# A change to a kernel

A Trainium2 kernel in Tile for eight cores. Each change is traced through the code before it is run; then its result is given, and at the end why.

## The inputs

From the reference program:

~~~python
kernel_name = 'mk_decoder_postln_d1_seqx_r8_91e4fd'
~~~

The reference program's inputs, by name, type and shape, before any split over the cores:

~~~text
x: bfloat16 [64, 64, 256]
ctx_2048: bfloat16 [64, 64, 256]
L0_attn_W_Q: bfloat16 [16, 256, 16]
L0_attn_W_K: bfloat16 [16, 256, 16]
L0_attn_W_V: bfloat16 [16, 256, 16]
L0_attn_W_G: bfloat16 [256, 256]
L0_attn_W_O: bfloat16 [256, 256]
L0_attn_gn_weight: bfloat16 [256]
L0_attn_gn_bias: bfloat16 [256]
L0_xattn_Wq: bfloat16 [256, 256]
L0_xattn_Wk: bfloat16 [64, 256]
L0_xattn_Wv: bfloat16 [64, 256]
L0_xattn_Wfc: bfloat16 [256, 256]
L0_xattn_bfc: bfloat16 [256]
L0_ffn_w1: bfloat16 [1024, 256]
L0_ffn_b1: bfloat16 [1024]
L0_ffn_w2: bfloat16 [256, 1024]
L0_ffn_b2: bfloat16 [256]
~~~

## The kernel

This version passes the check below.

~~~python
from contextlib import ExitStack
import ml_dtypes
import numpy as np
from concourse import bass, mybir
from concourse.libnrt import PhysicalAddress
from concourse.replica_groups import get_dma_mask_from_physical, logical_to_physical_core_id
BF = mybir.dt.bfloat16
FP = mybir.dt.float32
ALU = mybir.AluOpType
ACT = mybir.ActivationFunctionType
AX = mybir.AxisListType
ET = mybir.EngineType
SHIFT = 20.0
CORES = ("core_a", "core_b", "hbm")
def input_shard_spec():
    return {
        "x": (CORES, None, None),
        "ctx_2048": (CORES, None, None),
        "L0_ffn_w1": (CORES, None),
        "L0_ffn_w2": (None, CORES),
    }
def _tables():
    S, d, nh = 64, 16, 16
    half = d // 2
    f = np.float64
    xscale = (np.arange(0, d, 2, dtype=f) + 0.4 * d) / (1.4 * d)
    pos = np.arange(S, dtype=f)
    scale = xscale[None, :] ** (pos[:, None] / 64)
    inv = 1.0 / 10000.0 ** (np.arange(half, dtype=f) / half)
    sinu = pos[:, None] * inv[None, :]
    sin, cos = np.sin(sinu), np.cos(sinu)
    gam = 1.0 - np.exp(np.linspace(np.log(1.0 / 32), np.log(1.0 / 64), nh))
    sgn = np.where(np.arange(d) % 2 == 0, -1.0, 1.0)
    dup = lambda t: np.repeat(t, 2, axis=-1)
    out = np.zeros((128, 4, 2, S))
    for c in range(2):
        for nl in range(8):
            n = c * 8 + nl
            rows = slice(nl * 16, nl * 16 + 16)
            gq = (gam[n] ** pos)[:, None]
            gk = (gam[n] ** (-pos))[:, None]
            out[rows, 0, c] = (dup(cos * scale) * gq).T
            out[rows, 1, c] = (dup(sin * scale) * gq * sgn).T
            out[rows, 2, c] = (dup(cos / scale) * gk).T
            out[rows, 3, c] = (dup(sin / scale) * gk * sgn).T
    return out.reshape(128, 512)
def _consts():
    p = np.arange(128)
    ident = np.eye(128)
    blk = (p[:, None] // 16 == p[None, :] // 16) / 16.0
    causal = (np.arange(64)[None, :] >= (p % 64)[:, None]).astype(float)
    par = (p[:, None] // 16) % 2 == np.arange(2)[None, :]
    quad = (p[:, None] // 8) % 4 == np.arange(4)[None, :]
    pad = np.zeros((128, 2))
    cen = (np.eye(256) - 1.0 / 256).reshape(128, 512)
    return np.concatenate([ident, blk, causal, par, quad, pad, _tables(), cen], axis=1).astype(ml_dtypes.bfloat16)
C_HEAD = 328
C_TAB = 840
C_END = 1352
ORDER = """
msk_::0:0 xt0::0:0 xte0:A:0:0 rl0::0:0 xt1::1:0 rr1:G:0:0 xte1:D:0:0 xpkc0::2:0 rr0:A:0:0 xmkc0::0:0 rl1::0:0
xpks0::3:0 xpkc1::0:0 g0::1:0 ga0::0:0 xmks0::0:0 g1::2:0 ga1::0:0 kka0:G:0:0 xpqs0::3:0 xpqc0::1:0 tbl::0:0
kzm0:G:0:0 kv::2:0 xmkc1::0:0 wvp::0:0 xpks1::0:0 kve:A:0:0 xmqs0::0:0 xpqs1::3:0 xmqc0::0:0 ct1::1:0 s_00::0:0
wvs::0:0 wfr:A:0:0 xmks1::0:0 vt::2:0 s_01::1:0 xmqs1::0:0 vte::0:0 m00::0:0 ct0::0:0 v0::3:0 cte1:A:0:0
xpqc1::2:0 kvd:G:0:0 kka1:G:0:0 cte0:A:0:0 ve0:A:0:0 v1::1:0 ve1:A:0:0 kxp0::0:0 m01::0:0 kzm1:G:0:0 y0::3:0
ysq0::0:0 xmqc1::0:0 s_11::0:0 kxp1::2:0 wop::0:0 kxe0:A:0:0 s_10::1:0 gn0::1:0 m11::0:0 wos1:G:0:0 kxe1:A:0:0
vxp::0:0 gnl0::0:0 oa0::2:0 m10::0:0 y1::1:0 yga0::0:0 gya0::0:0 wos0:G:0:0 vb_::3:0 vbe::0:0 vxe:A:0:0
ysq1::0:0 ob0::0:0 gn1::0:0 ab_::0:0 oa1::3:0 yga1::0:0 lsq01::0:0 lv01::1:0 gnl1::0:0 gya1::0:0 wxp::0:0
ll01::0:0 wxe:D:0:0 ob1::0:0 wfp::1:0 lsq11::0:0 kzp0::0:0 lx01::0:0 xq0::0:0 cc1::0:0 kzp1::0:0 x1ba0::0:0
lv11::2:0 xqe0:D:0:0 t1::0:0 ll11::0:0 xs11::0:0 t2::0:0 wfe:D:0:0 lx11::0:0 t3::0:0 xe_11::0:0 xs01::1:0
t40::0:0 xe_01::0:0 t41::0:0 xq1::2:0 xs00::0:0 xe_00::0:0 x1ba1::0:0 xs10::1:0 xqe1:D:0:0 xe_10::0:0 t5::1:0
xs21::0:0 xe_21::0:0 xv0::3:0 xs20::1:0 t6:D:0:0 xr0::0:0 xv1::0:0 xe_20::0:0 xr1::0:0 fa0::0:0 xs31::0:0
xo0::2:0 xs30::1:0 fb0::1:0 xoe0:D:0:0 xe_31::0:0 xv2::3:0 fc0::0:0 xe_30::0:0 cc2::0:0 xf0::0:0 exo::0:0
xv3::2:0 xr2::0:0 cond0::1:0 lsq02::0:0 lv02::1:0 xr3::0:0 xo1::3:0 fa1::0:0 ll02::0:0 xoe1:D:0:0 fb1::2:0
fc1::0:0 lx02::0:0 xf1::1:0 cond1::3:0 lsq12::0:0 lv12::3:0 ll12::0:0 tbg::0:0 fu02::2:0 fu00::0:0 lx12::0:0
fg00::0:0 fu01::3:0 fg01::0:0 fg02::0:0 fu10::1:0 fu03::0:0 fd00::0:0 fd01::0:0 fd02::0:0 fg03::0:0 x2ba0::0:0
x2ba1::0:0 fg10::0:0 fd03::0:0 ba01::0:0 fu11::3:0 fg11::0:0 fu12::2:0 fu13::0:0 ba00::0:0 fd10::1:0 bp_01::0:0
bn01::0:0 bp_00::0:0 bn00::0:0 ex0::0:0 fg12::0:0 fe10::1:0 fe11::0:0 fg13::0:0 fd11::0:0 fe12::0:0 fe13::0:0
fd12::0:0 tbl3::0:0 ba11::0:0 fd13::0:0 bl1::0:0 ba10::0:0 bn11::0:0 bl0::0:0 bn10::0:0 ex1::0:0
"""
def kernel(tc, ins, outs):
    nc = tc.nc
    V, A, G, PE = nc.vector, nc.scalar, nc.gpsimd, nc.tensor
    groups = [list(range(8))]
    cdram = nc.inline_tensor(_consts(), name="ktab")
    out = outs[0]
    with (
        tc.sbuf_pool(name="sb", bufs=1) as sb,
        tc.psum_pool(name="psc", bufs=1) as psc,
        tc.psum_pool(name="pmm", bufs=1) as pmm,
        tc.manual_schedule(engines={ET.PE, ET.Activation, ET.DVE, ET.Pool, ET.SP}),
    ):
        cur = ["", 0, 0]
        def mm(shape, dt=FP):
            t = pmm.tile(shape, dt, name="mmt", tag=f"mm{cur[1]}")
            if cur[2]:
                flat = t[:].rearrange("p a b -> p (a b)") if len(shape) == 3 else t[:]
                for _ in range(cur[2]):
                    PE.matmul(flat, wz[:, 0:128], wz[:], start=True, stop=True)
            return t
        def sc():
            t = psc.tile([128, 2, 512], FP, name="sct", tag=f"sc{cur[1]}")
            for _ in range(cur[2]):
                PE.matmul(t[:, 0, :], wz[:, 0:128], wz[:], start=True, stop=True)
            return t
        def T(name, shape, dt=BF):
            return sb.tile(shape, dt, name=name)
        def rows2(key):
            return ins[key][:, :].rearrange("(c p) e -> p c e", p=128)
        def heads_src(name):
            return ins["L0_attn_" + name][:, :, :].rearrange("n (p c) d -> p n (c d)", c=2)
        xn = T("xn", [128, 4, 256])
        con = T("con", [128, C_END])
        w1n = T("w1n", [128, 256])
        w2n = T("w2n", [128, 2, 128])
        wk = T("wk", [128, 16, 2, 16])
        wq = T("wq", [128, 16, 2, 16])
        wv = T("wv", [128, 16, 2, 16])
        wg = T("wg", [128, 2, 256])
        cn = T("cn", [128, 4, 256])
        wkv = T("wkv", [128, 256])
        wo = T("wo", [128, 2, 256])
        wxq = T("wxq", [128, 2, 256])
        wfc = T("wfc", [128, 2, 256])
        vrow = T("vrow", [16, 128])
        xsrc = ins["x"][:, :, :].rearrange("b s h -> (b s) h").rearrange("(t p) h -> p t h", p=128)
        flat = "p n c d -> p n (c d)"
        nc.sync.dma_start(out=xn[:, 0:2, :], in_=xsrc[:, 0:2, :])
        nc.scalar.dma_start(out=con[:, 0:C_HEAD], in_=cdram[:, 0:C_HEAD])
        nc.sync.dma_start(out=xn[:, 2:4, :], in_=xsrc[:, 2:4, :])
        A.preload_act_table_set("silu_and_others")
        nc.scalar.dma_start(out=wk[:].rearrange(flat), in_=heads_src("W_K"))
        G.dma_start(out=w1n[:], in_=ins["L0_ffn_w1"][:, :])
        nc.sync.dma_start(out=con[:, C_HEAD:C_TAB], in_=cdram[:, C_HEAD:C_TAB])
        nc.sync.dma_start(out=wq[:].rearrange(flat), in_=heads_src("W_Q"))
        G.dma_start(out=w2n[:], in_=rows2("L0_ffn_w2"))
        nc.sync.dma_start(out=wg[:], in_=ins["L0_attn_W_G"][:, :].rearrange("(p c) e -> p c e", c=2))
        nc.sync.dma_start(out=wv[:].rearrange(flat), in_=heads_src("W_V"))
        nc.sync.dma_start(out=cn[:], in_=ins["ctx_2048"][:, :, :].rearrange("b s h -> (b s) h").rearrange("(t p) h -> p t h", p=128))
        nc.sync.dma_start(out=wkv[0:64, :], in_=ins["L0_xattn_Wk"][:, :])
        nc.sync.dma_start(out=wkv[64:128, :], in_=ins["L0_xattn_Wv"][:, :])
        nc.sync.dma_start(out=con[:, C_TAB:C_END], in_=cdram[:, C_TAB:C_END])
        nc.sync.dma_start(out=wo[:], in_=rows2("L0_attn_W_O"))
        nc.sync.dma_start(out=wxq[:], in_=rows2("L0_xattn_Wq"))
        nc.sync.dma_start(out=wfc[:], in_=ins["L0_xattn_Wfc"][:, :].rearrange("(p c) e -> p c e", c=2))
        for key, lo, n in (("L0_ffn_b1", 0, 8), ("L0_attn_gn_weight", 8, 2), ("L0_attn_gn_bias", 10, 2), ("L0_xattn_bfc", 12, 2), ("L0_ffn_b2", 14, 2)):
            G.dma_start(out=vrow[lo:lo + n, :], in_=ins[key][:].rearrange("(c p) -> c p", p=128))
        ident = con[:, 0:128]
        blk = con[:, 128:256]
        causal = con[:, 256:320]
        tab = con[:, C_HEAD:C_TAB].rearrange("p (k c s) -> p k c s", k=4, c=2)
        cen = con[:, C_TAB:C_END].rearrange("p (c e) -> p c e", c=2)
        wz = T("wz", [128, 512])
        V.memset(wz[:], 0.0)
        ones = T("ones", [128, 128])
        V.memset(ones[:], 1.0 / 256)
        onec = T("onec", [128, 1])
        V.memset(onec[:], 1.0)
        onef = T("onef", [128, 128], FP)
        V.memset(onef[:], 1.0)
        onerow = T("onerow", [1, 128])
        V.memset(onerow[:], 1.0)
        eps = T("eps", [128, 1], FP)
        V.memset(eps[:], 1e-5)
        shf = T("shf", [128, 1], FP)
        V.memset(shf[:], -SHIFT)
        mhalf = T("mhalf", [128, 1], FP)
        V.memset(mhalf[:], -0.5)
        onesb = T("onesb", [128, 128])
        V.memset(onesb[:], 1.0)
        vb = T("vb", [128, 8, 8, 32])
        V.memset(vb[:], 0.0)
        vx = T("vx", [128, 8, 8, 2, 9])
        V.memset(vx[:], 0.0)
        for j in range(2):
            V.memset(vx[64 * j:64 * j + 64, :, :, j, 8:9], 1.0)
        wps = mm([128, 512])
        for _ in range(6):
            PE.matmul(wps[:], wz[:, 0:128], wz[:], start=True, stop=True)
        msk = T("msk", [128, 6], FP)
        par, quad = msk[:, 0:2], msk[:, 2:6]
        ab = T("ab", [128, 2], FP)
        aball = T("aball", [128, 8, 2], FP)
        xT = T("xT", [128, 2, 512])
        cT = T("cT", [128, 2, 512])
        kz = T("kz", [128, 2, 8, 2, 64])
        qc = T("qc", [128, 2, 512])
        qs = T("qs", [128, 2, 512])
        kc = T("kc", [128, 2, 512])
        ks = T("ks", [128, 2, 512])
        kk = T("kk", [128, 2, 512])
        gate = T("gate", [128, 2, 512])
        ret = T("ret", [128, 2, 4, 8, 64])
        gy = T("gy", [128, 2, 512])
        yg = T("yg", [128, 2, 512])
        x1T = T("x1T", [128, 2, 512])
        x1b = T("x1b", [128, 2, 512])
        x2T = T("x2T", [128, 2, 512])
        sq = T("sq", [128, 3, 2, 512])
        rs = T("rs", [128, 3, 2, 512], FP)
        rb = T("rb", [128, 3, 2, 512])
        wvc = T("wvc", [128, 2, 256])
        wow = T("wow", [128, 2, 256])
        wob = T("wob", [128, 2, 256])
        wkvT = T("wkvT", [128, 2, 128])
        wkd = T("wkd", [128, 2, 8, 4, 8])
        wxqT = T("wxqT", [128, 2, 256])
        wfcT = T("wfcT", [128, 2, 256])
        kx = T("kx", [128, 2, 512])
        kzx = T("kzx", [128, 2, 8, 4, 64])
        vecf = T("vecf", [128, 16], FP)
        bfcc = T("bfcc", [128, 2], FP)
        def HS(hf):
            return slice(hf * 256, hf * 256 + 256)
        P = {}
        atoms = {}
        def at(fn, *args):
            atoms[fn.__name__ + "".join(str(a) for a in args)] = lambda: fn(*args)
        def cp(dst, src):
            (V.tensor_copy if cur[0] == "D" else A.copy)(dst, src)
        def proj(w, src, hf):
            ps = mm([128, 2, 256])
            for co in range(2):
                for c in range(2):
                    PE.matmul(ps[:, co, :], w[:, c, co * 128:(co + 1) * 128], src[:, c, HS(hf)], start=(c == 0), stop=(c == 1))
            return ps
        def transp4(src, hf, strided):
            ps = mm([128, 2, 256], BF)
            for tt in range(2):
                s = src[:, 2 * hf + tt, :]
                s = s.rearrange("p (m c) -> p c m", c=2) if strided else s.rearrange("p (c m) -> p c m", c=2)
                for c in range(2):
                    PE.transpose(ps[:, c, tt * 128:(tt + 1) * 128], s[:, c, :], ident)
            return ps
        def msk_():
            V.tensor_copy(msk[:], con[:, 320:326])
        def xt(hf):
            P["xt", hf] = transp4(xn, hf, True)
        def xte(hf):
            cp(xT[:, :, HS(hf)], P["xt", hf][:])
        wkk, wkr, wqq, wqr = (T(n, [128, 2, 256]) for n in ("wkk", "wkr", "wqq", "wqr"))
        def rl(k):
            t, w = ((wkk, wk), (wqq, wq))[k]
            V.tensor_copy(t[:].rearrange("p c (n d) -> p n c d", d=16), w[:])
        def rr(k):
            t, w = ((wkr, wk), (wqr, wq))[k]
            for c in range(2):
                (G.tensor_copy if cur[0] == "G" else A.copy)(
                    t[:, c, :].rearrange("p (n m two) -> p n m two", m=8, two=2),
                    w[:, :, c, :].rearrange("p n (m two) -> p n m two", two=2)[:, :, :, ::-1],
                )
        XP = {"kc": (kc, wkk, 2), "ks": (ks, wkr, 3), "qc": (qc, wqq, 0), "qs": (qs, wqr, 1)}
        def xp(k, hf):
            P[k, hf] = proj(XP[k][1], xT, hf)
        def tabm(k, dst, src, hf):
            V.tensor_tensor(
                dst.rearrange("p c (b s) -> p c b s", s=64),
                src.rearrange("p c (b s) -> p c b s", s=64),
                tab[:, k, :, :].unsqueeze(2).broadcast_to([128, 2, 4, 64]),
                ALU.mult,
            )
        def xm(k, hf):
            tabm(XP[k][2], XP[k][0][:, :, HS(hf)], P[k, hf][:], hf)
        xev = T("xev", [128, 4, 2, 256])
        def xe(k, hf):
            A.copy(xev[:, XP[k][2], :, :], P[k, hf][:])
        def xm2(k, hf):
            tabm(XP[k][2], XP[k][0][:, :, HS(hf)], xev[:, XP[k][2], :, :], hf)
        def kka(hf):
            (G if cur[0] == "G" else V).tensor_tensor(kk[:, :, HS(hf)], kc[:, :, HS(hf)], ks[:, :, HS(hf)], ALU.add)
        def kzm(hf):
            for v in range(2):
                args = (kz[:, :, hf * 4:hf * 4 + 4, v, :], kk[:, :, HS(hf)].rearrange("p c (b s) -> p c b s", s=64), par[:, v:v + 1])
                if cur[0] == "G":
                    G.tensor_scalar(*args, 1.0, ALU.mult, ALU.mult)
                else:
                    V.tensor_scalar(*args, None, ALU.mult)
        def g(hf):
            P["g", hf] = proj(wg, xT, hf)
        def ga(hf):
            A.activation(gate[:, :, HS(hf)], P["g", hf][:], ACT.Silu)
        def tbl():
            P["tab"] = "e"
            A.preload_act_table_set("natural_log_exp_and_others")
        def wvp():
            vm = T("vm", [128, 32], FP)
            V.tensor_reduce(out=vm[:], in_=wv[:].rearrange("p n c d -> p (n c) d"), axis=AX.X, op=ALU.add)
            vm2 = T("vm2", [128, 16, 2])
            V.tensor_scalar(vm2[:].rearrange("p n c -> p (n c)"), vm[:], 1.0 / 16, None, ALU.mult)
            P["vm2"] = vm2
        def wvs():
            G.tensor_tensor(
                wvc[:].rearrange("p c (n d) -> p n c d", d=16), wv[:],
                P["vm2"][:].unsqueeze(3).broadcast_to([128, 16, 2, 16]), ALU.subtract)
        def v(hf):
            pV = mm([128, 4, 128])
            P["v", hf] = pV
            for b in range(4):
                for c in range(2):
                    for u in range(2):
                        PE.matmul(
                            pV[64 * u:64 * u + 64, b, :],
                            xT[:, c, hf * 256 + b * 64:hf * 256 + b * 64 + 64],
                            wvc[:, c, :].rearrange("p (q two d) -> p q two d", two=2, d=16)[:, :, u, :],
                            start=(c == 0), stop=(c == 1),
                        )
        def ve(hf):
            pV = P["v", hf]
            for u in range(2):
                cp(vb[64 * u:64 * u + 64, hf * 4:hf * 4 + 4, :, 16 * u:16 * u + 16], pV[64 * u:64 * u + 64, :, :].rearrange("p b (q d) -> p b q d", d=16))
        def s_(hf, rp):
            ps = sc()
            P["s", hf, rp] = ps
            for b in range(4):
                for c in range(2):
                    tok = slice(hf * 256 + b * 64, hf * 256 + b * 64 + 64)
                    for i, q in enumerate((qc, qs)):
                        for r in (2 * rp, 2 * rp + 1):
                            rows = slice(32 * r, 32 * r + 32)
                            o = ps[:, r % 2, (b * 2 + c) * 64:(b * 2 + c) * 64 + 64]
                            lw = kz[rows, c, hf * 4 + b, :, :].rearrange("p a k -> p (a k)")
                            PE.matmul(o, lw, q[rows, c, tok], start=(i == 0), stop=(i == 1), tile_position=(32 * r, 0))
        def m(hf, rp):
            V.tensor_tensor(
                ret[:, hf, 2 * rp:2 * rp + 2, :, :].rearrange("p r k s -> p (r k) s"),
                P["s", hf, rp][:].rearrange("p r (k s) -> p (r k) s", s=64),
                causal.unsqueeze(1).broadcast_to([128, 16, 64]),
                ALU.mult,
            )
        def y(hf):
            pY = mm([128, 2, 256])
            P["y", hf] = pY
            for rp in range(2):
                for c in range(2):
                    for b in range(4):
                        for r in (2 * rp, 2 * rp + 1):
                            PE.matmul(pY[32 * r:32 * r + 32, c, b * 64:b * 64 + 64], vb[:, hf * 4 + b, c * 4 + r, :], ret[:, hf, r, b * 2 + c, :], start=True, stop=True, tile_position=(0, 32 * r))
        def ysq(hf):
            A.activation(sq[:, 0, :, HS(hf)], P["y", hf][:], ACT.Square)
        def yga(hf):
            V.tensor_tensor(yg[:, :, HS(hf)], P["y", hf][:], gate[:, :, HS(hf)], ALU.mult)
        def gn(hf):
            pv = mm([128, 2, 256])
            P["gn", hf] = pv
            for c in range(2):
                PE.matmul(pv[:, c, :], blk, sq[:, 0, c, HS(hf)], start=True, stop=True)
        def gnl(hf):
            hs = HS(hf)
            A.activation(rs[:, 0, :, hs], P["gn", hf][:], ACT.Ln, bias=eps[:])
            A.activation(rb[:, 0, :, hs], rs[:, 0, :, hs], ACT.Exp, scale=-0.5)
        def gya(hf):
            hs = HS(hf)
            V.tensor_tensor(gy[:, :, hs], yg[:, :, hs], rb[:, 0, :, hs], ALU.mult)
        vecb = T("vecb", [128, 16])
        def vt():
            pt = mm([128, 16], BF)
            P["vt"] = pt
            PE.transpose(pt[:], vrow[:], ident[0:16, 0:16])
        def vte():
            A.copy(vecb[:], P["vt"][:])
            A.copy(vecf[:], vecb[:])
        def vb_():
            pb = mm([128, 1])
            P["vb"] = pb
            for c in range(2):
                PE.matmul(pb[:], ones[:], vecb[:, 12 + c:13 + c], start=(c == 0), stop=(c == 1))
        def vbe():
            V.tensor_tensor(bfcc[:], vecf[:, 12:14], P["vb"][:].broadcast_to([128, 2]), ALU.subtract)
        def wop():
            om = T("om", [128, 2], FP)
            V.tensor_reduce(out=om[:], in_=wo[:], axis=AX.X, op=ALU.add)
            om2 = T("om2", [128, 2], FP)
            V.tensor_scalar(om2[:], om[:], 1.0 / 256, None, ALU.mult)
            P["om2"] = om2
            nb = T("nb", [128, 4], FP)
            P["nb"] = nb
            V.scalar_tensor_tensor(nb[:].rearrange("p (k c) -> p k c", k=2), om[:].unsqueeze(1).broadcast_to([128, 2, 2]), -1.0 / 256, vecf[:, 8:12].rearrange("p (k c) -> p k c", k=2), ALU.mult, ALU.mult)
        def wos(k):
            om2 = P["om2"]
            for c in range(2):
                t = (wow, wob)[k]
                j = 8 + 2 * k + c
                if cur[0] == "G":
                    G.tensor_scalar(t[:, c, :], wo[:, c, :], vecf[:, j:j + 1], P["nb"][:, 2 * k + c:2 * k + c + 1], ALU.mult, ALU.add)
                    continue
                V.tensor_scalar(t[:, c, :], wo[:, c, :], om2[:, c:c + 1], vecf[:, j:j + 1], ALU.subtract, ALU.mult)
        def oa(hf):
            pr = mm([128, 2, 256])
            P["pr", hf] = pr
            for co in range(2):
                cs = slice(co * 128, co * 128 + 128)
                for k, (w, src) in enumerate(((cen, xT), (wob, gate))):
                    for c in range(2):
                        PE.matmul(pr[:, co, :], w[:, c, cs], src[:, c, HS(hf)], start=(k == 0 and c == 0 and co == 0), stop=False)
        def ob(hf):
            pr = P["pr", hf]
            for co in range(2):
                for c in range(2):
                    PE.matmul(pr[:, co, :], wow[:, c, co * 128:co * 128 + 128], gy[:, c, HS(hf)], start=False, stop=(c == 1 and co == 1))
        def lsq(hf, slot):
            A.activation(sq[:, slot, :, HS(hf)], P["pr", hf][:], ACT.Square)
        def lv(hf, slot):
            pv = mm([128, 256])
            P["lv", hf] = pv
            for c in range(2):
                PE.matmul(pv[:], ones[:], sq[:, slot, c, HS(hf)], start=(c == 0), stop=(c == 1))
        def ll(hf, slot):
            hs = HS(hf)
            A.activation(rs[:, slot, 0, hs], P["lv", hf][:], ACT.Ln, bias=eps[:])
            A.activation(rb[:, slot, 0, hs], rs[:, slot, 0, hs], ACT.Exp, scale=-0.5)
        def lx(hf, slot):
            hs = HS(hf)
            dst = (None, x1T, x2T)[slot]
            V.tensor_tensor(dst[:, :, hs], P["pr", hf][:], rb[:, slot, 0:1, hs].broadcast_to([128, 2, 256]), ALU.mult)
        def x1ba(hf):
            for c in range(2):
                G.tensor_scalar(x1b[:, c, HS(hf)], x1T[:, c, HS(hf)], 1.0, bfcc[:, c:c + 1], ALU.mult, ALU.add)
        ve2 = T("ve2", [128, 2, 2], FP)
        rd2 = T("rd2", [128, 2, 2], FP)
        diag = T("diag", [128, 2, 2, 128])
        def tv(hf):
            pv = mm([128, 2])
            P["tv", hf] = pv
            for t in range(2):
                for c in range(2):
                    tok = slice(hf * 256 + t * 128, hf * 256 + t * 128 + 128)
                    PE.matmul(pv[:, t:t + 1], sq[:, 2, c, tok], ones[:, 0:1], start=(c == 0), stop=(c == 1))
        def tve(hf):
            V.tensor_scalar(ve2[:, hf, :], P["tv", hf][:], 1e-5, None, ALU.add)
        def tpw(hf):
            G.tensor_tensor(rd2[:, hf, :], ve2[:, hf, :], mhalf[:].broadcast_to([128, 2]), ALU.pow)
        def tdg(hf):
            for t in range(2):
                V.tensor_scalar(diag[:, hf, t, :], ident, rd2[:, hf, t:t + 1], None, ALU.mult)
        def tb(hf):
            pb = mm([128, 1, 256])
            P["tb", hf] = pb
            PE.matmul(pb[:, 0, :], onesb[:], diag[:, hf, :, :].rearrange("p t k -> p (t k)"), start=True, stop=True)
        def tbe(hf):
            cp(rb[:, 2, 0, HS(hf)], P["tb", hf][:, 0, :])
        def ct(hf):
            P["ct", hf] = transp4(cn, hf, False)
        def cte(hf):
            cp(cT[:, :, HS(hf)], P["ct", hf][:])
        def kv():
            ps = mm([128, 2, 128], BF)
            P["kv"] = ps
            for c in range(2):
                PE.transpose(ps[:, c, :], wkv[:, c * 128:(c + 1) * 128], ident)
        def kve():
            cp(wkvT[:], P["kv"][:])
        def kvd():
            for c in range(2):
                (G.tensor_copy if cur[0] == "G" else A.copy)(wkd[:, c, :, :, :], wkvT[:, c, 0:64].rearrange("p (g d) -> p g d", d=8).unsqueeze(2).broadcast_to([128, 8, 4, 8]))
        def kxp(c):
            ps = mm([128, 512])
            P["kx", c] = ps
            for ci in range(2):
                PE.matmul(ps[:], wkd[:, ci, 4 * c:4 * c + 4, :, :].rearrange("p g j d -> p (g j d)"), cT[:, ci, :], start=(ci == 0), stop=(ci == 1))
        def kxe(c):
            cp(kx[:, c, :], P["kx", c][:])
        def kzp(c):
            for j in range(4):
                G.tensor_scalar(kzx[:, c, :, j, :], kx[:, c, :].rearrange("p (b s) -> p b s", s=64), quad[:, j:j + 1], 1.0, ALU.mult, ALU.mult)
        def vxp():
            ps = mm([128, 8, 64])
            P["vx"] = ps
            for b in range(8):
                for ci in range(2):
                    for j in range(2):
                        PE.matmul(ps[64 * j:64 * j + 64, b, :], cT[:, ci, b * 64:b * 64 + 64], wkvT[:, ci, 64:128], start=(ci == 0), stop=(ci == 1))
        def vxe():
            for j in range(2):
                rows = slice(64 * j, 64 * j + 64)
                cp(vx[rows, :, :, j, 0:8], P["vx"][rows, :, :].rearrange("p b (g d) -> p b g d", d=8))
        def wxp():
            ps = mm([128, 2, 256], BF)
            P["wx"] = ps
            for ci in range(2):
                for co in range(2):
                    PE.transpose(ps[:, ci, co * 128:(co + 1) * 128], wxq[:, co, ci * 128:(ci + 1) * 128], ident)
        def wxe():
            cp(wxqT[:], P["wx"][:])
        wfr_t = T("wfr_t", [128, 2, 256])
        def wfr():
            for e in range(2):
                (G.tensor_copy if cur[0] == "G" else cp)(
                    wfr_t[:, e, :].rearrange("q (p g k) -> q p g k", p=2, k=16),
                    wfc[:, e, :].rearrange("q (g p k) -> q p g k", p=2, k=16),
                )
        def wfp():
            ps = mm([128, 2, 256])
            P["wf"] = ps
            for ci in range(2):
                for e in range(2):
                    PE.matmul(ps[:, ci, :], wfr_t[:, e, ci * 128:(ci + 1) * 128], cen[:, e, :], start=(e == 0), stop=(e == 1))
        def wfe():
            cp(wfcT[:], P["wf"][:])
        wall = T("wall", [128, 8, 512])
        wmine = T("wmine", [128, 512])
        absum = T("absum", [128, 2], FP)
        thr = T("thr", [128, 2], FP)
        nthr = T("nthr", [128, 2], FP)
        wneg = T("wneg", [128, 512])
        wter = T("wter", [128, 512])
        def ab_():
            V.tensor_reduce(out=ab[:, 0:1], in_=w1n[:], axis=AX.X, op=ALU.add, apply_absolute_value=True)
            V.tensor_reduce(out=ab[:, 1:2], in_=w2n[:], axis=AX.XY, op=ALU.add, apply_absolute_value=True)
        def cc1():
            with tc.collective(replica_groups=groups, shared_outs=[aball[:]], sems=1) as cc:
                inc = cc.remote_dma_broadcast_einops(aball[:], ab[:], remote_sem=cc.sems[0], repeat="R p f -> S p R f")
                cc.wait_inc(cc.sems[0], inc, acquire=[aball[:]])
        def t1():
            V.tensor_reduce(out=absum[:], in_=aball[:].rearrange("p r k -> p k r"), axis=AX.X, op=ALU.add)
        def t2():
            P["t2"] = mm([128, 2])
            PE.matmul(P["t2"][:], onef[:], absum[:], start=True, stop=True)
        def t3():
            V.tensor_scalar(thr[:], P["t2"][:], 2.0 ** -18, 0.7, ALU.mult, ALU.mult)
            V.tensor_scalar(nthr[:], thr[:], -1.0, None, ALU.mult)
        def t4(i):
            src = (w1n[:], w2n[:].rearrange("p c f -> p (c f)"))[i]
            sl = slice(256 * i, 256 * i + 256)
            V.tensor_scalar(wneg[:, sl], src, nthr[:, i:i + 1], None, ALU.is_le)
            V.scalar_tensor_tensor(wter[:, sl], src, thr[:, i:i + 1], wneg[:, sl], ALU.is_ge, ALU.subtract)
        def t5():
            pw = mm([128, 512], BF)
            P["t5"] = pw
            for i in range(4):
                PE.transpose(pw[:, i * 128:(i + 1) * 128], wter[:, i * 128:(i + 1) * 128], ident)
        def t6():
            cp(wmine[:], P["t5"][:])
        def cc2():
            with tc.collective(replica_groups=groups, shared_outs=[wall[:]], sems=1) as cc:
                inc = cc.remote_dma_broadcast_einops(wall[:], wmine[:], remote_sem=cc.sems[0], repeat="R p f -> S p R f")
                cc.wait_inc(cc.sems[0], inc, acquire=[wall[:]])
        qT = T("qT", [128, 2, 512])
        pex = T("pex", [128, 4, 4, 512])
        osb = T("osb", [128, 4, 256])
        rec = T("rec", [128, 4, 32], FP)
        oT = T("oT", [128, 2, 512])
        def xq(hf):
            P["xq", hf] = proj(wxqT, x1T, hf)
        def xqe(hf):
            cp(qT[:, :, HS(hf)], P["xq", hf][:])
        def xs(bpi, rp):
            ps = sc()
            P["xs", bpi, rp] = ps
            for b2 in range(2):
                b = bpi * 2 + b2
                for c in range(2):
                    for p in range(2):
                        idx = (b2 * 2 + c) * 2 + p
                        for r in (2 * rp, 2 * rp + 1):
                            rows = slice(32 * r, 32 * r + 32)
                            PE.matmul(
                                ps[:, r % 2, idx * 64:idx * 64 + 64],
                                kzx[rows, c, b, 2 * p:2 * p + 2, :].rearrange("p a k -> p (a k)"),
                                qT[rows, c, b * 64:b * 64 + 64],
                                start=True, stop=True, tile_position=(32 * r, 0),
                            )
        def xe_(bpi, rp):
            A.activation(pex[:, bpi, 2 * rp:2 * rp + 2, :], P["xs", bpi, rp][:], ACT.Exp, bias=shf[:], scale=8.0 ** -0.5)
        def xv(bpi):
            po = mm([128, 2, 8, 2, 9])
            P["xv", bpi] = po
            for rp in range(2):
                for gg in (2 * rp, 2 * rp + 1, 2 * rp + 4, 2 * rp + 5):
                    c, r = gg // 4, gg % 4
                    for b2 in range(2):
                        k = (b2 * 2 + c) * 128
                        PE.matmul(
                            po[:, b2, gg, :, :].rearrange("p a d -> p (a d)"),
                            pex[:, bpi, r, k:k + 128],
                            vx[:, bpi * 2 + b2, gg, :, :].rearrange("p a d -> p (a d)"),
                            start=True, stop=True,
                        )
        def xr(bpi):
            xrm(bpi, P["xv", bpi][:])
        def xrm(bpi, po):
            po3 = po.rearrange("p b g a d -> p (b g a) d")
            V.reciprocal(rec[:, bpi, :].unsqueeze(2), po3[:, :, 8:9])
            V.tensor_tensor(osb[:, bpi, :].rearrange("p (h d) -> p h d", d=8), po3[:, :, 0:8], rec[:, bpi, :].unsqueeze(2).broadcast_to([128, 32, 8]), ALU.mult)
        g1 = T("g1", [128, 2, 64])
        g2 = T("g2", [128, 2, 64])
        flag = T("flag", [1, 2], mybir.dt.int32)
        def fa(hf):
            r2 = rec[:, 2 * hf:2 * hf + 2, :].rearrange("p b h -> p (b h)")
            V.tensor_scalar(g1[:, hf, :], r2, 1e-33, None, ALU.is_ge)
            V.scalar_tensor_tensor(g2[:, hf, :], r2, 1e30, g1[:, hf, :], ALU.is_le, ALU.mult)
        def fb(hf):
            P["fb", hf] = mm([1, 64])
            PE.matmul(P["fb", hf][:], onec[:], g2[:, hf, :], start=True, stop=True)
        def fc(hf):
            V.tensor_reduce(out=flag[:, hf:hf + 1], in_=P["fb", hf][:], axis=AX.X, op=ALU.min)
        att = T("att", [64, 4, 512])
        dif = T("dif", [64, 512], FP)
        mx = T("mx", [64, 8], FP)
        qb = T("qb", [128, 2, 64])
        kb = T("kb", [128, 2, 256])
        vb1 = T("vb1", [128, 8, 18])
        pxb = T("pxb", [128, 4, 256])
        recb = T("recb", [64, 32], FP)
        osbb = T("osbb", [64, 8, 256])
        def cond(hf):
            rv = nc.values_load(flag[:, hf:hf + 1], min_val=0, max_val=256)
            with tc.If(rv < 128, preferred_fallthrough_block=False):
                if P["tab"] != "e":
                    A.preload_act_table_set("natural_log_exp_and_others")
                bs = mm([128, 512])
                with tc.For_i(4 * hf, 4 * hf + 4) as b:
                    V.tensor_copy(qb[:], qT[:, :, bass.ds(b * 64, 64)])
                    V.tensor_copy(kb[:].rearrange("p c (o j k) -> p c o j k", o=1, k=64), kzx[:, :, bass.ds(b, 1), :, :])
                    V.tensor_copy(vb1[:].rearrange("p g (o a d) -> p o g a d", o=1, a=2), vx[:, bass.ds(b, 1), :, :, :])
                    for r in range(4):
                        rows = slice(32 * r, 32 * r + 32)
                        for c in range(2):
                            PE.matmul(bs[0:64, c * 256:c * 256 + 256], qb[rows, c, :], kb[rows, c, :], start=True, stop=True, tile_position=(32 * r, 0))
                        sv = bs[0:64, :].rearrange("p (m k) -> p m k", k=64)
                        V.tensor_reduce(out=mx[:], in_=sv, axis=AX.X, op=ALU.max)
                        V.tensor_tensor(dif[:].rearrange("p (m k) -> p m k", k=64), sv, mx[:].unsqueeze(2).broadcast_to([64, 8, 64]), ALU.subtract)
                        A.activation(att[:, r, :], dif[:], ACT.Exp, scale=8.0 ** -0.5)
                    for r in range(4):
                        for m4 in range(4):
                            PE.matmul(bs[:, m4 * 64:m4 * 64 + 64], att[:, r, m4 * 128:m4 * 128 + 128], ident[0:64, 0:64], start=True, stop=True)
                        V.tensor_copy(pxb[:, r, :], bs[:, 0:256])
                    po = bs[0:64, 0:288].rearrange("p (g a d) -> p g a d", g=8, a=2)
                    for gg in range(8):
                        for p in range(2):
                            k = (gg // 4 * 2 + p) * 64
                            PE.matmul(po[:, gg, p, :], pxb[:, gg % 4, k:k + 64], vb1[:, gg, :], start=True, stop=True)
                    po3 = po.rearrange("p g q (h d) -> p (g q h) d", d=9)
                    V.reciprocal(recb[:].unsqueeze(2), po3[:, :, 8:9])
                    V.tensor_tensor(osbb[:, bass.ds(b, 1), :].rearrange("p o (h d) -> p (o h) d", d=8), po3[:, :, 0:8], recb[:].unsqueeze(2).broadcast_to([64, 32, 8]), ALU.mult)
                for p in range(2):
                    V.tensor_copy(
                        osb[64 * p:64 * p + 64, 2 * hf:2 * hf + 2, :].rearrange("q t (b g k) -> q (t b) g k", b=2, k=16),
                        osbb[:, 4 * hf:4 * hf + 4, :].rearrange("q b (g p k) -> q b p g k", p=2, k=16)[:, :, p, :, :],
                    )
                bo = bs[:].rearrange("p (c t) -> p c t", c=2)
                for t in range(4):
                    PE.matmul(bo[:, :, t * 64:t * 64 + 64], osb[:, hf * 2 + t // 2, (t % 2) * 128:(t % 2) * 128 + 128], ident, start=True, stop=True)
                V.tensor_copy(oT[:, :, HS(hf)], bo)
                xfm(hf, P["pr", hf][:])
                if P["tab"] != "e":
                    A.preload_act_table_set("gelu_and_others")
        def xo(hf):
            pt = mm([128, 2, 256], BF)
            P["xo", hf] = pt
            for bp in range(2):
                for b2 in range(2):
                    t0 = bp * 128 + b2 * 64
                    PE.transpose(pt[:, :, t0:t0 + 64], osb[:, hf * 2 + bp, b2 * 128:(b2 + 1) * 128], ident)
        def xoe(hf):
            cp(oT[:, :, HS(hf)], P["xo", hf][:])
        def xf(hf):
            hs = HS(hf)
            pr = mm([128, 2, 256])
            P["pr", hf] = pr
            xfm(hf, pr[:])
        def xfm(hf, pr):
            hs = HS(hf)
            for co in range(2):
                cs = slice(co * 128, co * 128 + 128)
                PE.matmul(pr[:, co, :], ident, x1b[:, co, hs], start=True, stop=False)
                for c in range(2):
                    PE.matmul(pr[:, co, :], wfcT[:, c, cs], oT[:, c, hs], start=False, stop=(c == 1))
        hT = T("hT", [128, 8, 512])
        every = [T("every0", [128, 8, 512]), T("every1", [128, 8, 256]), T("every2", [128, 8, 256])]
        def tbg():
            P["tab"] = "g"
            A.preload_act_table_set("gelu_and_others")
        def fu(hf, q):
            ps = mm([128, 2, 256])
            P["fu", hf, q] = ps
            for i in range(2):
                for c in range(2):
                    PE.matmul(ps[:, i, :], wall[:, 2 * q + i, c * 128:(c + 1) * 128], x2T[:, c, HS(hf)], start=(c == 0), stop=(c == 1))
        def fg(hf, q):
            for i in range(2):
                f = 2 * q + i
                A.activation(hT[:, f, HS(hf)], P["fu", hf, q][:, i, :], ACT.Gelu, bias=vecf[:, f:f + 1])
        def tsel(t, hf, i):
            return t[:, HS(hf)].rearrange("p (t two) -> p t two", two=2)[:, :, i]
        x2b = T("x2b", [128, 2, 512])
        def x2ba(hf):
            for c in range(2):
                G.tensor_scalar(x2b[:, c, HS(hf)], x2T[:, c, HS(hf)], 1.0, vecf[:, 14 + c:15 + c], ALU.mult, ALU.add)
        def fdm(hf, i, f):
            o = P["pf", hf, i]
            if f == 7:
                for c in range(2):
                    PE.matmul(o[:, c * 128:(c + 1) * 128], tsel(x2b[:, c, :], hf, i), ident, start=False, stop=False)
            PE.matmul(o, tsel(hT[:, f, :], hf, i), wall[:, f, 256:512], start=(f == 0), stop=(f == 7))
        def fd(hf, q):
            if q == 0:
                t = sc()
                for i in range(2 - hf):
                    P["pf", hf, i] = t[:, i, 0:256]
            for f in (2 * q, 2 * q + 1):
                for i in range(2 - hf):
                    fdm(hf, i, f)
        def fe(hf, q):
            if q == 0:
                P["pf", hf, 1] = mm([128, 512])[:, 0:256]
            for f in (2 * q, 2 * q + 1):
                fdm(hf, 1, f)
        mine = T("mine", [128, 2, 2, 256])
        st = T("st", [128, 2, 2, 6], FP)
        mv = T("mv", [128, 2, 2, 2], FP)
        ve3 = T("ve3", [128, 2, 2], FP)
        rd3 = T("rd3", [128, 2, 2], FP)
        def ba(hf, i):
            V.bn_stats(st[:, hf, i, :], P["pf", hf, i])
            V.bn_aggr(mv[:, hf, i, :], st[:, hf, i, :])
            if hf == 0:
                V.tensor_scalar(ve3[:, hf, i:i + 1], mv[:, hf, i, 1:2], 1e-5, None, ALU.add)
        rl3 = T("rl3", [128, 2], FP)
        def tbl3():
            A.preload_act_table_set("natural_log_exp_and_others")
        def bl(i):
            A.activation(rl3[:, i:i + 1], mv[:, 1, i, 1:2], ACT.Ln, bias=eps[:])
            A.activation(rd3[:, 1, i:i + 1], rl3[:, i:i + 1], ACT.Exp, scale=-0.5)
        def bp_(hf, i):
            G.tensor_tensor(rd3[:, hf, i:i + 1], ve3[:, hf, i:i + 1], mhalf[:], ALU.pow)
        def bn(hf, i):
            V.tensor_scalar(mine[:, hf, i, :], P["pf", hf, i], mv[:, hf, i, 0:1], rd3[:, hf, i:i + 1], ALU.subtract, ALU.mult)
        outv = out[:, :, :].rearrange("b s d -> (b s) d").rearrange("(r h p i) d -> h p r (i d)", r=8, h=2, p=128)
        stack = ExitStack()
        def exo():
            P["cc"] = stack.enter_context(tc.collective(replica_groups=groups, shared_outs=[e[:] for e in every], sems=3))
        def ex(hf):
            cc = P["cc"]
            pieces = ((0, slice(0, 512)),) if hf == 0 else ((1, slice(0, 256)), (2, slice(256, 512)))
            for arm in tc.SwitchCoreId([ET.Pool, ET.SP], n=128):
                rank = arm.logical % 8
                phys = [logical_to_physical_core_id(arm.logical - rank + r, arm.node_id_4) for r in range(8)]
                target = PhysicalAddress.from_phys(phys[0], node_id=arm.node_id_4)
                for sem, cols in pieces:
                    cc.remote_dma(
                        every[sem][:, rank, :],
                        mine[:, hf, :, :].rearrange("p i d -> p (i d)")[:, cols],
                        remote_sem=cc.sems[sem],
                        pid=target.pnc,
                        routing_id=target.rid,
                        dma_engine_mask=get_dma_mask_from_physical(arm.pa.phys, phys[0]),
                    )
                if rank == 0:
                    inc = sum(bin(get_dma_mask_from_physical(p, phys[0])).count("1") for p in phys)
                    for sem, cols in pieces:
                        cc.wait_inc(cc.sems[sem], inc, acquire=[every[sem][:]])
                        nc.sync.dma_start(out=outv[hf][:, :, cols], in_=every[sem][:])
            if hf:
                stack.close()
        for fn in (msk_, tbl, wvp, vt, vte, vb_, vbe, wop, wvs, kv, kve, kvd, vxp, vxe, wxp, wxe, wfr, wfp, wfe, ab_, cc1, t1, t2, t3, t5, t6, cc2, exo, tbg, tbl3):
            at(fn)
        for i in range(2):
            at(bl, i)
        for hf in range(2):
            for fn in (xt, xte, rl, rr, kka, kzm, g, ga, v, ve, y, ysq, yga, gn, gnl, gya, oa, ob, x1ba, tv, tve, tpw, tdg, tb, tbe, ct, cte, kxp, kxe, kzp, t4, xq, xqe, fa, fb, fc, cond, xo, xoe, xf, x2ba, ex, wos):
                at(fn, hf)
            for k in XP:
                for fn in (xp, xm, xe, xm2):
                    at(fn, k, hf)
            for k in range(2):
                for fn in (s_, m, ba, bp_, bn):
                    at(fn, hf, k)
            for k in (1, 2):
                for fn in (lsq, lv, ll, lx):
                    at(fn, hf, k)
            for q in range(4):
                for fn in (fu, fg, fd, fe):
                    at(fn, hf, q)
        for bpi in range(4):
            for fn in (xv, xr):
                at(fn, bpi)
            for rp in range(2):
                at(xs, bpi, rp)
                at(xe_, bpi, rp)
        for item in ORDER.split():
            name, eng, slot, warm = item.split(":")
            cur[:] = eng, int(slot), int(warm)
            atoms[name]()
~~~

## The check

Each version is built for the chip and then run in the instruction-level simulator with its race detector on. The run must end, and the outputs must be finite and agree with the reference within bounds. A version can fail by a data race, a semaphore race, a deadlock, NaN or inf, wrong values, a read of memory that it has not written, or a refusal by the build. The simulator fills memory that was never written with NaN and refuses most reads of bytes that still belong to an earlier tile. Tile gives a tile its slot at its first write; tiles of one tag take their slots in the order in which the code first writes them, while other ready work may be reordered; a deadlock over slots is found when the kernel is built.

## Change 1, to the kernel above

~~~diff
--- before.py
+++ after.py
@@ -58,25 +58,26 @@
 C_TAB = 840
 C_END = 1352
 ORDER = """
-msk_::0:0 xt0::0:0 xte0:A:0:0 rl0::0:0 xt1::1:0 rr1:G:0:0 xte1:D:0:0 xpkc0::2:0 rr0:A:0:0 xmkc0::0:0 rl1::0:0
-xpks0::3:0 xpkc1::0:0 g0::1:0 ga0::0:0 xmks0::0:0 g1::2:0 ga1::0:0 kka0:G:0:0 xpqs0::3:0 xpqc0::1:0 tbl::0:0
-kzm0:G:0:0 kv::2:0 xmkc1::0:0 wvp::0:0 xpks1::0:0 kve:A:0:0 xmqs0::0:0 xpqs1::3:0 xmqc0::0:0 ct1::1:0 s_00::0:0
-wvs::0:0 wfr:A:0:0 xmks1::0:0 vt::2:0 s_01::1:0 xmqs1::0:0 vte::0:0 m00::0:0 ct0::0:0 v0::3:0 cte1:A:0:0
-xpqc1::2:0 kvd:G:0:0 kka1:G:0:0 cte0:A:0:0 ve0:A:0:0 v1::1:0 ve1:A:0:0 kxp0::0:0 m01::0:0 kzm1:G:0:0 y0::3:0
-ysq0::0:0 xmqc1::0:0 s_11::0:0 kxp1::2:0 wop::0:0 kxe0:A:0:0 s_10::1:0 gn0::1:0 m11::0:0 wos1:G:0:0 kxe1:A:0:0
-vxp::0:0 gnl0::0:0 oa0::2:0 m10::0:0 y1::1:0 yga0::0:0 gya0::0:0 wos0:G:0:0 vb_::3:0 vbe::0:0 vxe:A:0:0
-ysq1::0:0 ob0::0:0 gn1::0:0 ab_::0:0 oa1::3:0 yga1::0:0 lsq01::0:0 lv01::1:0 gnl1::0:0 gya1::0:0 wxp::0:0
-ll01::0:0 wxe:D:0:0 ob1::0:0 wfp::1:0 lsq11::0:0 kzp0::0:0 lx01::0:0 xq0::0:0 cc1::0:0 kzp1::0:0 x1ba0::0:0
-lv11::2:0 xqe0:D:0:0 t1::0:0 ll11::0:0 xs11::0:0 t2::0:0 wfe:D:0:0 lx11::0:0 t3::0:0 xe_11::0:0 xs01::1:0
-t40::0:0 xe_01::0:0 t41::0:0 xq1::2:0 xs00::0:0 xe_00::0:0 x1ba1::0:0 xs10::1:0 xqe1:D:0:0 xe_10::0:0 t5::1:0
-xs21::0:0 xe_21::0:0 xv0::3:0 xs20::1:0 t6:D:0:0 xr0::0:0 xv1::0:0 xe_20::0:0 xr1::0:0 fa0::0:0 xs31::0:0
-xo0::2:0 xs30::1:0 fb0::1:0 xoe0:D:0:0 xe_31::0:0 xv2::3:0 fc0::0:0 xe_30::0:0 cc2::0:0 xf0::0:0 exo::0:0
-xv3::2:0 xr2::0:0 cond0::1:0 lsq02::0:0 lv02::1:0 xr3::0:0 xo1::3:0 fa1::0:0 ll02::0:0 xoe1:D:0:0 fb1::2:0
-fc1::0:0 lx02::0:0 xf1::1:0 cond1::3:0 lsq12::0:0 lv12::3:0 ll12::0:0 tbg::0:0 fu02::2:0 fu00::0:0 lx12::0:0
-fg00::0:0 fu01::3:0 fg01::0:0 fg02::0:0 fu10::1:0 fu03::0:0 fd00::0:0 fd01::0:0 fd02::0:0 fg03::0:0 x2ba0::0:0
-x2ba1::0:0 fg10::0:0 fd03::0:0 ba01::0:0 fu11::3:0 fg11::0:0 fu12::2:0 fu13::0:0 ba00::0:0 fd10::1:0 bp_01::0:0
-bn01::0:0 bp_00::0:0 bn00::0:0 ex0::0:0 fg12::0:0 fe10::1:0 fe11::0:0 fg13::0:0 fd11::0:0 fe12::0:0 fe13::0:0
-fd12::0:0 tbl3::0:0 ba11::0:0 fd13::0:0 bl1::0:0 ba10::0:0 bn11::0:0 bl0::0:0 bn10::0:0 ex1::0:0
+xt1::0:0 xte1:A:0:0 rr0:G:0:0 msk_::0:0 xt0::1:0 rr1:A:0:0 rl0::0:0 xte0:D:0:0 xpkc1::2:0 xmkc1::0:0 xpkc0::3:0
+xmkc0::0:0 xpks0::0:0 g1::1:0 ga1::0:0 g0::2:0 xmks0::0:0 xpqs0::3:0 rl1::0:0 kka0:G:0:0 kv::0:0 ga0::0:0
+xpks1::1:0 wvp::0:0 kve:A:0:0 kzm0:G:0:0 xpqc0::2:0 xmqs0::0:0 xmks1::0:0 xpqc1::0:0 kvd:A:0:0 tbl::0:0 vt::3:0
+wfr:A:0:0 xmqc0::0:0 xmqc1::0:0 xpqs1::1:0 xmqs1::0:0 vte::0:0 wvs::0:0 s_00::0:0 s_01::1:0 m01::0:0 kka1:G:0:0
+m00::0:0 ct0::2:0 ct1::0:0 cte0:A:0:0 v0::1:0 wop::0:0 v1::3:0 cte1:A:0:0 ve0:A:0:0 kzm1:G:0:0 kxp1::2:0
+wxp::0:0 s_10::1:0 kxe1:A:0:0 y0::1:0 wxe:A:0:0 ysq0::0:0 s_11::0:0 kxp0::2:0 yga0::0:0 gn0::0:0 ve1:A:0:0
+wos1:G:0:0 wos0:G:0:0 kzp1::0:0 gnl0::0:0 m10::0:0 m11::0:0 kxe0:A:0:0 wfp::1:0 oa0::3:0 y1::0:0 ysq1::0:0
+gya0::0:0 wfe:D:0:0 ob0::0:0 yga1::0:0 vb_::2:0 lsq01::0:0 gn1::1:0 vbe::0:0 ab_::0:0 cc1::0:0 lv01::0:0
+gnl1::0:0 gya1::0:0 ll01::0:0 lx01::0:0 oa1::2:0 ob1::0:0 xq0::1:0 xqe0:D:0:0 kzp0::0:0 lsq11::0:0 lv11::0:0
+ll11::0:0 vxp::3:0 xs01::1:0 xs00::0:0 xe_01::0:0 t1::0:0 t2::1:0 lx11::0:0 t3::0:0 xe_00::0:0 xq1::0:0
+xs11::1:0 xe_11::0:0 vxe:D:0:0 xs10::0:0 xqe1:D:0:0 xe_10::0:0 xv0::2:0 xs20::1:0 xe_20::0:0 t41::0:0 t40::0:0
+xr0::0:0 xs21::0:0 xe_21::0:0 xv1::1:0 xr1::0:0 xs30::1:0 fa0::0:0 t5::3:0 xo0::0:0 t6:D:0:0 xoe0:D:0:0
+xs31::0:0 fb0::2:0 fc0::0:0 xe_30::0:0 xe_31::0:0 x1ba0::0:0 x1ba1::0:0 cc2::0:0 exo::0:0 xv2::1:0 xr2::0:0
+xf0::3:0 xv3::0:0 cond0::2:0 lsq02::0:0 lv02::2:0 ll02::0:0 xr3::0:0 fa1::0:0 xo1::1:0 xoe1:D:0:0 lx02::0:0
+x2ba0::0:0 fb1::0:0 fc1::0:0 xf1::2:0 tbg::0:0 cond1::1:0 lsq12::0:0 fu00::1:0 tv1::3:0 tve1::0:0 tpw1::0:0
+tdg1::0:0 fg00::0:0 fu01::0:0 fu02::3:0 fd00::1:0 tb1::1:0 fg01::0:0 tbe1:D:0:0 fg02::0:0 fu03::0:0 fg03::0:0
+lx12::0:0 fd01::0:0 fd02::0:0 fd03::0:0 ba00::0:0 fu10::3:0 fg10::0:0 x2ba1::0:0 fu11::1:0 fg11::0:0 fu12::2:0
+bp_00::0:0 ba01::0:0 bp_01::0:0 fu13::0:0 fg12::0:0 bn00::0:0 bn01::0:0 ex0::0:0 fe10::3:0 fd10::0:0 fg13::0:0
+tbl3::0:0 fd11::0:0 fd12::0:0 fe11::0:0 fd13::0:0 fe12::0:0 fe13::0:0 ba10::0:0 ba11::0:0 bl0::0:0 bl1::0:0
+bn10::0:0 bn11::0:0 ex1::0:0
 """
 def kernel(tc, ins, outs):
     nc = tc.nc
@@ -309,15 +310,16 @@
             for u in range(2):
                 cp(vb[64 * u:64 * u + 64, hf * 4:hf * 4 + 4, :, 16 * u:16 * u + 16], pV[64 * u:64 * u + 64, :, :].rearrange("p b (q d) -> p b q d", d=16))
         def s_(hf, rp):
-            ps = sc()
-            P["s", hf, rp] = ps
+            P["s", hf, rp] = sc()
+            if not rp:
+                return
             for b in range(4):
                 for c in range(2):
                     tok = slice(hf * 256 + b * 64, hf * 256 + b * 64 + 64)
                     for i, q in enumerate((qc, qs)):
-                        for r in (2 * rp, 2 * rp + 1):
+                        for r in range(4):
                             rows = slice(32 * r, 32 * r + 32)
-                            o = ps[:, r % 2, (b * 2 + c) * 64:(b * 2 + c) * 64 + 64]
+                            o = P["s", hf, r // 2][:, r % 2, (b * 2 + c) * 64:(b * 2 + c) * 64 + 64]
                             lw = kz[rows, c, hf * 4 + b, :, :].rearrange("p a k -> p (a k)")
                             PE.matmul(o, lw, q[rows, c, tok], start=(i == 0), stop=(i == 1), tile_position=(32 * r, 0))
         def m(hf, rp):
@@ -543,38 +545,40 @@
             P["xq", hf] = proj(wxqT, x1T, hf)
         def xqe(hf):
             cp(qT[:, :, HS(hf)], P["xq", hf][:])
-        def xs(bpi, rp):
+        def xs(bpi, b2):
             ps = sc()
-            P["xs", bpi, rp] = ps
-            for b2 in range(2):
-                b = bpi * 2 + b2
-                for c in range(2):
-                    for p in range(2):
-                        idx = (b2 * 2 + c) * 2 + p
-                        for r in (2 * rp, 2 * rp + 1):
-                            rows = slice(32 * r, 32 * r + 32)
-                            PE.matmul(
-                                ps[:, r % 2, idx * 64:idx * 64 + 64],
-                                kzx[rows, c, b, 2 * p:2 * p + 2, :].rearrange("p a k -> p (a k)"),
-                                qT[rows, c, b * 64:b * 64 + 64],
-                                start=True, stop=True, tile_position=(32 * r, 0),
-                            )
-        def xe_(bpi, rp):
-            A.activation(pex[:, bpi, 2 * rp:2 * rp + 2, :], P["xs", bpi, rp][:], ACT.Exp, bias=shf[:], scale=8.0 ** -0.5)
+            P["xs", bpi, b2] = ps
+            b = bpi * 2 + b2
+            for c in range(2):
+                for p in range(2):
+                    for r in (0, 2, 1, 3):
+                        rows = slice(32 * r, 32 * r + 32)
+                        k = ((r % 2) * 4 + c * 2 + p) * 64
+                        PE.matmul(
+                            ps[:, r // 2, k:k + 64],
+                            kzx[rows, c, b, 2 * p:2 * p + 2, :].rearrange("p a k -> p (a k)"),
+                            qT[rows, c, b * 64:b * 64 + 64],
+                            start=True, stop=True, tile_position=(32 * r, 0),
+                        )
+        def xe_(bpi, b2):
+            A.activation(
+                pex[:, bpi, :, b2 * 256:b2 * 256 + 256],
+                P["xs", bpi, b2][:].rearrange("p t (r k) -> p (t r) k", r=2),
+                ACT.Exp, bias=shf[:], scale=8.0 ** -0.5,
+            )
         def xv(bpi):
             po = mm([128, 2, 8, 2, 9])
             P["xv", bpi] = po
-            for rp in range(2):
-                for gg in (2 * rp, 2 * rp + 1, 2 * rp + 4, 2 * rp + 5):
+            for b2 in range(2):
+                for gg in range(8):
                     c, r = gg // 4, gg % 4
-                    for b2 in range(2):
-                        k = (b2 * 2 + c) * 128
-                        PE.matmul(
-                            po[:, b2, gg, :, :].rearrange("p a d -> p (a d)"),
-                            pex[:, bpi, r, k:k + 128],
-                            vx[:, bpi * 2 + b2, gg, :, :].rearrange("p a d -> p (a d)"),
-                            start=True, stop=True,
-                        )
+                    k = (b2 * 2 + c) * 128
+                    PE.matmul(
+                        po[:, b2, gg, :, :].rearrange("p a d -> p (a d)"),
+                        pex[:, bpi, r, k:k + 128],
+                        vx[:, bpi * 2 + b2, gg, :, :].rearrange("p a d -> p (a d)"),
+                        start=True, stop=True,
+                    )
         def xr(bpi):
             xrm(bpi, P["xv", bpi][:])
         def xrm(bpi, po):
@@ -688,7 +692,7 @@
                 G.tensor_scalar(x2b[:, c, HS(hf)], x2T[:, c, HS(hf)], 1.0, vecf[:, 14 + c:15 + c], ALU.mult, ALU.add)
         def fdm(hf, i, f):
             o = P["pf", hf, i]
-            if f == 7:
+            if f == 1:
                 for c in range(2):
                     PE.matmul(o[:, c * 128:(c + 1) * 128], tsel(x2b[:, c, :], hf, i), ident, start=False, stop=False)
             PE.matmul(o, tsel(hT[:, f, :], hf, i), wall[:, f, 256:512], start=(f == 0), stop=(f == 7))
~~~

### Trace

1. The diff, hunk by hunk.
 - ORDER: all atoms re-sequenced. Engine letters and mm0–mm3 / sc0–sc1 slots change. `tv1 tve1 tpw1 tdg1 tb1 tbe1` replace `lv12 ll12`, and `tbg` now precedes `cond1`.
 - `s_`: rp=0 only allocates; rp=1 writes both sc tiles, r over 0..3, bank `[r // 2][r % 2]`.
 - `xs`: second argument becomes b2. One sc tile takes all four r, bank `r // 2`, columns `((r % 2) * 4 + c * 2 + p) * 64`.
 - `xe_`: output `pex[:, bpi, :, b2*256...]`, input regrouped.
 - `xv`: loop order b2, gg.
 - `fdm`: the x2b matmuls move from f == 7 to f == 1.

2. ORDER, first third, tag by tag.
 - mm0 goes xt1, xpks0, kv, xpqc1, ct1, wxp, gn0, y1. The readers xte1, xmks0, kve, xmqc1, cte1, wxe and gnl0 each precede the next owner.
 - mm1 goes xt0, g1, xpks1, xpqs1, v0, y0, wfp, gn1. The readers xte0, ga1, xmks1, xmqs1, ve0, yga0 and wfe each come in time.
 - mm2 goes xpkc1, g0, xpqc0, ct0, kxp1, kxp0, vb_, oa1, with xmkc1, ga0, xmqc0, cte0, kxe1, kxe0 and vbe in time.
 - mm3 goes xpkc0, xpqs0, vt, v1, oa0, vxp, with xmkc0, xmqs0, vte, ve1 and lx01 in time.
 No slot cycle here.

3. ORDER, the rest.
 - mm1: xq0 (xqe0), t2 (t3), xv1 (xr1), xv2 (xr2), xo1 (xoe1), cond1, fu00 (fg00), tb1 (tbe1), fu11.
 - mm0: lv01, lv11, xq1 (xqe1), xo0 (xoe0), xv3 (xr3), fb1 (fc1), fu01 (fg01), fu03 (fg03), fu13.
 - mm2: oa1 (lx11), xv0 (xr0), fb0 (fc0), cond0, lv02 (ll02), xf1 (lx12), fu12.
 - mm3: t5 (t6), xf0 (lx02), tv1 (tve1), fu02 (fg02), fu10 (fg10), fe10.
 Each reader in parentheses precedes the next owner, so no deadlock over mm slots shows.

4. Producers before readers.
 - `xpkc1` needs xT half 1 and wkk: xte1 and rl0 come earlier. `xpqs0` needs wqr: rr1 is earlier. `kvd` follows kve.
 - `xs01` needs kzx for c=0,1 and qT half 0: kzp1, kzp0 and xqe0 are earlier. `xs20` needs qT half 1: xqe1 is earlier.
 - `xv0` needs vx: vxe is earlier. `xf0` needs x1b: x1ba0 is earlier.
 - `fe10` needs x2b half 1: x2ba1 is earlier.
 No unwritten read.

5. The tv chain. Does it give the same scale? `tv` sums squares against `ones` (1/256) into [128,1] columns per 128 tokens. `tve` adds 1e-5, and `tpw` raises to -0.5 on Pool with SBUF operands, which are legal there. `tdg` spreads the result onto a diagonal, and `onesb` broadcasts it to every partition. `tbe1` writes `rb[:, 2, 0, HS(1)]`, exactly what `lx12` reads. The second start in `tv` clears bits, not data, so column 0 survives. The chain closes as sound. Its newly written SBUF is about 1 KiB.

6. `tbg` before `cond1`. Inside the branch `P["tab"] != "e"` holds, so the exp set is loaded on entry and the gelu set at exit. `tbl3` comes after fg13, the last Gelu, and before bl0. This closes on those two lines.

7. `fdm`. For f=0 the matmul has start=True over the 256 columns. At f=1 the x2b matmuls add with start=False, and f=7 stops. `fd00` needs x2b half 0, and `x2ba0` is earlier. fd hf=0 uses two banks of sc1, and hf=1 uses sc0 plus mm3 for `fe`. Each bank holds one group.

8. `s_`. Do row tiles share a bank? `o = P["s", hf, r // 2][:, r % 2, ...]`; an sc tile is [128,2,512] fp32, two banks of 2 KiB.
 - r=0: first tile, bank 0. r=1: first tile, bank 1. r=2: second tile, bank 0. r=3: second tile, bank 1.
 Four row tiles, four banks. At b=0,c=0 the columns are 0–63, in the middle (b=2,c=0) 256–319, at the end 448–511. Each bank sees i=0 start then i=1 stop before its next start. s_00/s_01 own sc0/sc1; s_10/s_11 own sc1/sc0 after m01 and m00. This one closes.

9. `xs`. The same question, for bpi=0, b2=1 (`xs01`, sc1), c=0, p=0, with `for r in (0, 2, 1, 3)`:
 - r=0: `ps[:, 0, 0:64]`, tile_position (0,0).
 - r=2: `ps[:, 1, 0:64]`, (64,0).
 - r=1: `ps[:, 0, 256:320]`, (32,0).
 - r=3: `ps[:, 1, 256:320]`, (96,0).
 So row tiles 0 and 1 both write bank 0, and 2 and 3 both write bank 1. All four write 128 partitions, so all quadrants coincide. Middle trip c=1,p=0: r=0 at 128, r=1 at 384, bank 0. Last trip: r=0 at 192, r=1 at 448.

10. Does anything order r=0 against r=1? No other engine's access falls between them, so no wait is generated; both are PE instructions with one r=2 matmul between. The Trainium skill's TensorE page has matmuls at different row groups running concurrently, starting about 4 ns apart. A 64-column stream takes about 27 ns even warm, so the write two places later overlaps the first. Queue order gives completion order, not disjoint PSUM access.

11. Is such an overlap allowed at disjoint columns? The Trainium skill's PSUM page says different row tiles may not access one PSUM bank at the same time and that software must synchronise them. It reports a collision error when two row tiles of one tiling mode write one bank × quadrant with four or more fp32 columns per matmul. Here there are 64. Interleaving the banks as 0,1,0,1 separates neighbours only; r=2 runs in its own rows and holds nothing back.

12. Did the replaced code have this? Old `xs` used `r % 2` with r in (2rp, 2rp+1): r=0 bank 0, r=1 bank 1, one row tile per bank for the life of the tile. The change breaks precisely that mapping. In `cond`, r does change within bank `bs`, but the DVE reads of `sv` fall between successive r.

13. `xe_` and `xv` values. "p t (r k) -> p (t r) k" gives row 2t+r = r_old with k = c*128 + p*64 + token. pex then holds b2*256 + c*128 + p*64, which `xv` reads through `(b2 * 2 + c) * 128`. The indices agree, so values alone would be right. The sc slots: xs01/xs00, xs11/xs10, xs20/xs21 and xs30/xs31 each follow the exp of the prior owner.

14. Weighing. Slots, producers, the tv chain and the `fdm` move hold. The one fault is in `xs`: row tiles 0 and 1 (and 2 and 3) write one bank with no wait between, in every call, independent of schedule. The forecast is a PSUM bank conflict between unordered PE writes, first in `xs01`. The remaining doubt is whether the detector counts writes that are one matmul apart.

Verdict before the run: it fails with a data race (chance of passing: 20 in 100).

### Result

The version failed with a data race.

~~~text
concourse.bass_interp.WorkerRaceCondition: Worker process crashed during simulation: 2 (exit code 1), 4 (exit code 1), 8 (exit code 1)
Worker 2 raised bass_rust.PsumBankConflict: PSUM bank conflict (core 1): PE WRITE(sct_748) and the earlier PE WRITE(sct_748) both use PSUM bank 2, partitions 0-31, and nothing orders them: the earlier instruction is PE instruction #744 and engine PE is only synchronized with PE instructions through #674. PSUM collision: two Tensor Engine matmuls from different row tiles (stationary operands at SBUF partitions 0 and 32, tiling mode 32x128) write the same PSUM bank quadrant (partitions 0-127 and 0-127) without ordering. The PE array runs different row tiles of one tiling mode concurrently; on tr [cut]
Prior Instruction I-749 :  PE Matmult wait:S[DVE_88]>=44 out=[dt.float32@sct_748_set:[[1024, 128], [1, 64]]] in=[dt.bfloat16@qT_222_set+64:[[1024, 32], [1, 64]], dt.bfloat16@kzx_202_set+256:[[4096, 32], [1, 128]]] start_tensor_calc=True stop_tensor_calc=True tile_size=(32, 128) tile_position=(0, 0) ldweights=False  layer=timed_kernel
Current Instruction I-751 :  PE Matmult out=[dt.float32@sct_748_set+256:[[1024, 128], [1, 64]]] in=[dt.bfloat16@qT_222_set+32832:[[1024, 32], [1, 64]], dt.bfloat16@kzx_202_set+131328:[[4096, 32], [1, 128]]] start_tensor_calc=True stop_tensor_calc=True tile_size=(32, 128) tile_position=(32, 0) ldweights=False  layer=timed_kernel
Prior Instruction Traceback:
File "kernel.py", line 787, in kernel
atoms[name]()
File "kernel.py", line 219, in <lambda>
atoms[fn.__name__ + "".join(str(a) for a in args)] = lambda: fn(*args)
File "kernel.py", line 557, in xs
PE.matmul(
~~~

## Trying a fix

Steps 9 to 11 found this fault: I-749, at `tile_position` (0, 0), and I-751, at (32, 0), are r=0 and r=1 of `xs01`, 256 columns apart in bank 2 of `sct_748`. A repair must give each row tile its own bank; a two-bank tile holds two, hence r pairs in `xs` and `xe_`.

~~~diff
--- before.py
+++ after.py
@@ -546,23 +546,23 @@
         def xqe(hf):
             cp(qT[:, :, HS(hf)], P["xq", hf][:])
-        def xs(bpi, b2):
+        def xs(bpi, rp):
             ps = sc()
-            P["xs", bpi, b2] = ps
-            b = bpi * 2 + b2
-            for c in range(2):
+            P["xs", bpi, rp] = ps
+            for b2, c in ((0, 0), (0, 1), (1, 0), (1, 1)):
+                b = bpi * 2 + b2
                 for p in range(2):
-                    for r in (0, 2, 1, 3):
+                    for r in (2 * rp, 2 * rp + 1):
                         rows = slice(32 * r, 32 * r + 32)
-                        k = ((r % 2) * 4 + c * 2 + p) * 64
+                        k = ((b2 * 2 + c) * 2 + p) * 64
                         PE.matmul(
-                            ps[:, r // 2, k:k + 64],
+                            ps[:, r % 2, k:k + 64],
                             kzx[rows, c, b, 2 * p:2 * p + 2, :].rearrange("p a k -> p (a k)"),
                             qT[rows, c, b * 64:b * 64 + 64],
                             start=True, stop=True, tile_position=(32 * r, 0),
                         )
-        def xe_(bpi, b2):
+        def xe_(bpi, rp):
             A.activation(
-                pex[:, bpi, :, b2 * 256:b2 * 256 + 256],
-                P["xs", bpi, b2][:].rearrange("p t (r k) -> p (t r) k", r=2),
+                pex[:, bpi, 2 * rp:2 * rp + 2, :],
+                P["xs", bpi, rp][:],
                 ACT.Exp, bias=shf[:], scale=8.0 ** -0.5,
             )
~~~

Each bank of an `xs` tile now takes one row tile, `r % 2` within its pair, and eight 64-column outputs fill its 512 columns. `xe_` writes the rows and columns that `xv` reads, and both `xe_` calls precede each `xv`. Tile count and slots do not change. The remaining risk is a fault hidden behind `xs01`, in the `tv` chain, the early `x2b` matmuls or the tail; the traced order shows none. Chance of passing: 84 in 100.

The patched version passed the check.

The run confirms that the regrouped `xs` and `xe_` pass; the patched version was not run on a chip. The patch cures the fault without a wait, and gives up only the change's split of `xs` and `xe_` by `b2`. It was run only with the other hunks, so none is proven alone. "in bank 2 of `sct_748`": the bank is PSUM bank 2, the tile's bank 0. "must give each row tile its own bank": an ordering wait would also do.

## Why change 1 failed

The deciding rule, in both the message and the Trainium skill's PSUM page, is that matmuls from different row tiles of one tiling mode must not write one bank in the same 32-partition quadrant at the same time; software has to order them. Before the change, `ps[:, r % 2, ...]` within one r pair kept a single row tile in each bank. A chip would be exposed too: that page reports error 1004, measured for such writes at four or more fp32 columns per matmul. The failing version was not run on a chip.

The trace in hindsight. The forecast was right, and steps 9 to 11 decided it. One clause of step 13 is false: `xs01` and `xs00` do not follow an exp. The prior owners of their slots are `s_10` and `s_11`, which the multiplies `m10` and `m11` read; both come earlier in ORDER, so no slot fault follows. Step 5's 1 KiB is about what the tiles of the tv chain occupy per partition; with hf=1 only about half of it is written. Step 14's doubt, "whether the detector counts writes that are one matmul apart", is settled: it does. Step 12's account of the old mapping is what the repair restores. The `s_` change that step 8 closed remains in the patched version, as do the new `xv` order and the `fdm` move.

To carry over. When row-tiled matmuls are regrouped into new PSUM tiles, tabulate row tile against bank and quadrant. Two row tiles of one tiling mode that write one bank in the same quadrant need a wait or an explicit drain that orders them, and neither disjoint columns nor another row tile's matmul between them supplies that order.
